# A change to a kernel

A Trainium2 kernel in raw Bass. Each change is traced through the code before it is run; then its result is given, and at the end why.

## The inputs

From the reference program:

~~~python
kernel_name = 'mk_conv_preact_d4_conv_nchw512_r4_4277fc'
~~~

The reference program's inputs, by name, type and shape:

~~~text
x: float32 [16, 128, 56, 56]
L0_conv_v_init: float32 [8, 16, 16]
L0_conv_weight: float32 [128, 1]
L0_conv_bias: float32 [128, 1]
L1_conv_dw_w: float32 [128, 1, 3, 3]
L1_conv_dw_b: float32 [128]
L1_conv_ln_g: float32 [128]
L1_conv_ln_b: float32 [128]
L1_conv_off_w: float32 [128, 288]
L1_conv_off_b: float32 [288]
L1_conv_mask_w: float32 [128, 144]
L1_conv_mask_b: float32 [144]
L1_conv_in_w: float32 [128, 128]
L1_conv_in_b: float32 [128]
L1_conv_out_w: float32 [128, 128]
L1_conv_out_b: float32 [128]
L2_conv_w_qkv: float32 [1536, 128]
L2_conv_window_tokens: float32 [128]
L2_conv_ln_w: float32 [32]
L2_conv_ln_b: float32 [32]
L2_conv_w_qk: float32 [1024, 512]
L2_conv_b_qk: float32 [1024]
L2_conv_w_out: float32 [128, 512]
L2_conv_b_out: float32 [128]
L3_conv_weight: float32 [128, 128, 3, 3]
L3_conv_bias: float32 [128]
L3_conv_mask_weight: float32 [128]
L3_conv_filter: float32 [128, 1]
~~~

## The kernel

This version passes the check below. Parts that the changes do not touch are left out, as marked.

~~~python
from contextlib import ExitStack
import concourse.bass as bass
from concourse import mybir
F32 = mybir.dt.float32
I32 = mybir.dt.int32
ALU = mybir.AluOpType
ACT = mybir.ActivationFunctionType
AX = mybir.AxisListType
N, C, H, W = 16, 128, 56, 56
PIX = H * W
GN_EPS = 1e-5
LN_EPS = 1e-5
# ... lines 13 to 15 left out
G1, P9, CG = 16, 9, 8
ROWS = 8
CHUNKS = H // ROWS
# ... lines 19 to 22 left out
T4 = 4
TY, TX, TR = 8, 14, 7
PT = TY * TX
IMGR, IMGC = TR + 4, T4 + 4
NH, DH, WS = 16, 32, 7
NWY = W // WS
NTOK = WS * WS + 1
PAIRS = NWY * NWY // 2
SLOT = 64
INNER = NH * DH
VD = DH + 1
SCALE = float(DH) ** -0.5
SHIFTS = 5
TAPS = SHIFTS * SHIFTS
RING = 2
OFFS = 3 * P9 * G1
HN = P9 * T4 * G1
N64 = T4 * G1
# ... lines 41 to 43 left out
GN0_AT, V1_AT, XP_AT, VAR_AT, BC_AT, OFF_AT = 2, 3, 8, 18, 20, 25
TWO = (CHUNKS + 1) // 2
DW_BLOCKS = (CHUNKS + 1) // 2
DW_SLOTS = (5, 5, 5) + (6, 6, 6) + (7, 7, 7) + (8, 8, 8) + (9, 9, 9) + (10, 10, 10) + (11, 11, 11) + (12, 12, 12) + (13, 13, 13) + (14, 14, 14) + (15, 15, 15) + (16, 16, 16)
CT_AT = {12: (0, 1), 13: (2, 3), 15: (4, 5), 17: (6,)}
TOK_Q, TURN_Q, Q2_Q, S2_Q, SOFT_Q, A2_Q, AGG_Q = 2, 6, (8, 10), 12, 15, 18, 20
GN_Q = AGG_Q + 17
CONV_Q = [GN_Q + 9 + j for j in range(3 * CHUNKS)]
# ... lines 52 to 58 stand in the diff
TINY = 1e-37
PRIME = 1
class Signal:
    def __init__(self, sem, per, prime):
        self.sem, self.per, self.prime = sem, per, prime
    def after(self, n):
        return n + self.prime
    def at(self, i, k=None):
        return i * self.per + (self.per if k is None else k) + self.prime
class Chain:
    def __init__(self, eng, sem):
        self.eng, self.sem, self.base, self.n = eng, sem, 0, 0
    def turn(self, i, per):
        if self.n:
            self.end()
        self.base, self.n, self.per = i * per, 0, per
    def end(self):
        assert self.per == self.n, (self.sem, self.per, self.n)
    def step(self, ins):
        self.mark(ins)
        self.settle()
# ... lines 80 to 84 left out
def build(nc, a):
    with ExitStack() as ctx:
# ... lines 87 to 106 left out
        b0, dwb, lng, lnb, outb, bout, cb, mw, filt, wtok = (cols[:, k:k + 1] for k in range(10))
# ... lines 108 to 124 left out
        neg1 = sb("neg1", [C, 1])
# ... lines 126 to 130 left out
        vp = sb("vp", [C, H + 2, W + 2])
        xa_rows = xa[:, :].rearrange("c (a y n) -> c y a n", a=TY, y=TR)
        xa_tile = xa[:, :].rearrange("c (a y b t) -> c y t a b", a=TY, y=TR, t=T4)
        xb_yx = xb[:, :].rearrange("c (h w) -> c h w", h=H)
        xb_rows = xb[:, :].rearrange("c (a y n) -> c y a n", a=TY, y=TR)
        xb_win = xb[:, :].rearrange("c (X i Y j) -> c X i Y j", X=NWY, i=WS, Y=NWY, j=WS)
        vp_in = vp[:, 1:H + 1, 1:W + 1]
        IMG = IMGR * IMGC * C
# ... lines 139 to 144 stand in the diff
        ARENA = G_AT + GAP
        arena = sb("arena", [C, ARENA])
        def carver(start=0):
# ... lines 148 to 154 left out
        cv = carver()
# ... lines 156 to 173 left out
        y1g = y1.rearrange("c (y t p) -> c y t p", y=TR, t=T4)
        cv = carver(CB_AT)
        om_later = cv(3 * HN)
        hat_later = cv(6 * HN).rearrange("p (a c n) -> p a c n", a=3, c=2)
        kw = [cv(TAPS * N64) for _ in range(2)]
# ... lines 179 to 184 stand in the diff
        hat_first = cv(6 * HN).rearrange("p (a c n) -> p a c n", a=3, c=2)
        om, hat = om_later, hat_later
        cv = carver(CB_AT + 3 * HN)
        my, dist, acc, part, at0 = cv(HN), cv(HN), cv(T4 * C), cv(T4 * C), cv(2 * P9 * T4)
# ... lines 189 to 191 left out
        cv = carver(CB_AT)
        e_sb = [cv(NH * SLOT).rearrange("p (o j) -> p o j", o=NH) for _ in range(2)]
        v_sb = [cv(NH * VD).rearrange("p (k d) -> p k d", k=NH) for _ in range(2)]
        xwb = [cv(NWY * SLOT).rearrange("p (w s) -> p w s", w=NWY) for _ in range(2)]
        cv = carver(CB_AT + HATS)
        qk = [cv(8 * QW).rearrange("p (m n) -> p m n", m=8) for _ in range(2)]
        ss = cv(NH * NTOK)
        et = [cv(NH * SLOT) for _ in range(2)]
        o_sb = [cv(INNER) for _ in range(2)]
        mxs = [cv(NH) for _ in range(2)]
        rec = [cv(NH) for _ in range(2)]
        cv = carver(G_AT)
        x1c = cv(PIX)
        var_rows, sd_rows = cv(CH), cv(CH)
        sdt = [cv(CH).rearrange("c (t p) -> c t p", t=T4) for _ in range(4)]
        x1c_tile = x1c.rearrange("c (a y b t) -> c y t a b", a=TY, y=TR, t=T4)
        cv = carver(G_AT)
# ... lines 209 to 213 left out
        cv = carver(G_AT)
# ... lines 215 to 220 left out
        cv = carver(G_AT)
        mk = cv(PIX).rearrange("p (h w) -> p h w", h=H)
        axy, rsum, rtmp = cv(2 * W), cv(2 * W), cv(2 * W)
        ps = ctx.enter_context(nc.psum_tensor("ps", [C, 8, 512], F32))
        wfd = nc.dram_tensor("windows_out", (NWY * NWY, NTOK, INNER), F32, kind="Internal").ap()
        signals = []
        def sig(name, per=1, prime=PRIME):
            signals.append(Signal(sem(name), per, prime))
            return signals[-1]
# ... lines 230 to 234 left out
        a_xt = [sig("a_xt0", 16), sig("a_xt1", 16)]
        a_gram = [sig("a_gram0"), sig("a_gram1")]
        a_cols, a_gm, a_var, a_sd = sig("a_cols"), sig("a_gm"), sig("a_var"), sig("a_sd")
        a_dr, a_scaled = sig("a_dr"), sig("a_scaled")
        c_d, c_p = sem("cov_dve"), sem("cov_pe")
        p_d, p_p = sig("pow_dve", POW_D), sig("pow_pe", POW_P)
        p_ls, p_sd = sig("pow_lambda"), sig("pow_sqrt")
        s_w0, s_cen, s_set = sem("w0_ready"), sem("centre_ready"), sem("set_up_done")
        s_zero = sem("image_zeroed")
        x_in, x_out = sig("x_in", 16), sig("x_out", 16 * CHUNKS)
        xb_s = sig("x_moved")
        l0_w, l0_p, l0_e = sig("l0_weights"), sig("l0_psum", CHUNKS), sig("l0_sbuf", CHUNKS)
        gn_st, gn_gm, gn_var, gn_sd, gn_ab = ([sig(f"gn{g}_{k}") for g in range(3)] for k in
                                              ("stats", "group", "var", "sd", "ab"))
        v1_in, v_t = sig("v1_in", CHUNKS), sig("v1_tiles", TR)
        xp_p, xp_s = sig("xproj_psum", TR), sig("xproj_sbuf", TR)
        cp_col, cp_img = sig("columns_copied", 2 * TY * 16), sig("rows_copied", 2 * 16)
        dw_d = sig("dw_taps", DW_BLOCKS)
        dw_p, dw_s = sig("dw_psum", CHUNKS), sig("dw_sbuf", CHUNKS)
# ... lines 254 to 261 stand in the diff
                                                              "res1_added"))
        nf_d, nf_p, nf_s, l1_s = sig("near_sbuf"), sig("near_psum"), sig("far_sbuf"), sig("l1_done")
# ... lines 264 to 266 left out
        l2_z, xw_s = sig("l2_zeroed", 5), sig("xwin", NWY)
        qk_p, qk_a, qk_d = sig("qk_psum", 8 * NWY), sig("qk_sbuf_act", 4 * NWY), sig("qk_sbuf_dve", 4 * NWY)
        s_p, s_s, v_p, v_s, ex_s = (sig(k, PAIRS) for k in ("s_psum", "s_shifted", "v_psum", "v_sbuf", "exps"))
        tr_p, tr_a, tr_d = sig("et_psum", 2 * PAIRS), sig("et_sbuf_act", PAIRS), sig("et_sbuf_dve", PAIRS)
        pv_p, o_s = sig("pv_psum", PAIRS), sig("o_sbuf", PAIRS)
        wf_out = [sig("wf_out0", 16 * PAIRS), sig("wf_out1", 16 * PAIRS)]
        wq_in, tok_in = sig("wqk2_loaded", 16), sig("tok_loaded", 32)
        (tk_v, tk_sd, tk_s, tk_g, gt_p, gt_s, q2_p, q2_s, s2_h, s2_p, s2_m, s2_e, a2_s, a2_p, a2_t) = (
            sig(k) for k in ("tok_var", "tok_sd", "tok_normed", "tok_gelu", "gft_psum", "gft_sbuf", "qk2_psum",
                             "qk2_sbuf", "s2_half", "s2_psum", "s2_shifted", "s2_exp", "a2_sbuf", "a2t_psum",
                             "a2t_sbuf"))
        wfs_in = [sig(f"wfs_loaded{u}", 32 * len(range(u, HALVES, 3))) for u in range(3)]
        ag_p, ag_s = sig("agg_psum", HALVES), sig("agg_sbuf", HALVES)
# ... lines 280 to 288 left out
        def alone(eng):
            eng.sem_inc(s_passed, 1)
# ... lines 291 to 302 left out
        def off_bank(c):
            return 6 if c else 4
        def offsets_of(c):
            return (om_later, hat_later) if c else (om_first, hat_first)
        @block.sync
        def _(sp):
# ... lines 309 to 328 left out
            def image_columns(n):
                sp.wait_ge(xp_s.sem, xp_s.at(n))
                for ty in range(TY):
                    p0 = ty * TX
                    sp.dma_start(img[p0 + 1:p0 + TX, 2:2 + TR, 0:2, :],
                                 img[p0:p0 + TX - 1, 2:2 + TR, T4:T4 + 2, :]).then_inc(cp_col.sem, 16)
                    sp.dma_start(img[p0:p0 + TX - 1, 2:2 + TR, 2 + T4:, :],
                                 img[p0 + 1:p0 + TX, 2:2 + TR, 2:4, :]).then_inc(cp_col.sem, 16)
            def image_rows(n):
                sp.wait_ge(cp_col.sem, cp_col.at(n))
                sp.dma_start(img[TX:PT, 0:2, :, :], img[0:PT - TX, TR:TR + 2, :, :]).then_inc(cp_img.sem, 16)
                sp.dma_start(img[0:PT - TX, 2 + TR:, :, :], img[TX:PT, 2:4, :, :]).then_inc(cp_img.sem, 16)
            def far_rows(n):
                with sp.If(is_far(sp, n)):
# ... lines 343 to 345 left out
                    for ty in range(TY):
# ... lines 347 to 350 left out
                        sp.dma_start(at0[own_tiles, 0:P9 * T4], a["c_places"][0:1, 0:P9 * T4].rearrange(
                            "a n -> (a n)").partition_broadcast(TX)).then_inc(f_t, 16)
                        sp.dma_start(at0[own_tiles, P9 * T4:], a["c_places"][ty * 2 * TR:ty * 2 * TR + 1, P9 * T4:].rearrange(
                            "a n -> (a n)").partition_broadcast(TX)).then_inc(f_t, 16)
                        sp.dma_start(first_x[own_tiles, :], a["c_places"].rearrange("(b k) n -> b k n", k=2 * T4)[
                            :, 0, P9 * T4 + T4:P9 * T4 + T4 + 1], allow_slow_non_contiguous=True).then_inc(f_t, 16)
# ... lines 357 to 362 left out
            def next_x(n):
                far_rows(n - 1)
                sp.wait_ge(of_p.sem, of_p.at(n - 1))
                load_x(n)
            def windows_out(i, s):
                sp.wait_ge(o_s.sem, o_s.at(i, s + 1))
                for wi in range(2):
                    w = 2 * s + wi
                    sp.dma_start(wfd[w:w + 1, :, :].rearrange("a n c -> (a n) c"),
                                 o_sb[s % 2][wi * SLOT:wi * SLOT + NTOK, :]).then_inc(wf_out[s % 2].sem, 16)
            def load_wqk2(i, n):
                sp.wait_ge(k_s.sem, k_s.at(n, 3))
# ... lines 375 to 425 left out
        def _(pool):
            for sg in signals:
                pool.sem_inc(sg.sem, sg.prime)
# ... lines 429 to 434 left out
            nc.gpsimd.memset(neg1[:, :], -1.0).then_inc(s_init, 1)
# ... lines 436 to 450 left out
            def zero_windows(i):
# ... lines 452 to 462 left out
                for u in range(2):
                    nc.gpsimd.memset(e_sb[u][:, :, NTOK:], 0.0).then_inc(l2_z.sem, 1)
# ... lines 465 to 470 left out
        def _(pe):
# ... lines 472 to 543 left out
            def taken(s, n):
                if s == GN0_AT:
                    pe.wait_ge(gn_var[0].sem, gn_var[0].at(n))
                elif XP_AT <= s < XP_AT + TWO:
                    pe.wait_ge(xp_s.sem, xp_s.at(n, min(2 * (s - XP_AT) + 2, TR)))
                elif s in CT_AT:
                    pe.wait_ge(dw_s.sem, dw_s.at(n, CT_AT[s][-1] + 1))
                elif s == VAR_AT:
                    pe.wait_ge(ln_d.sem, ln_d.at(n))
# ... lines 553 to 560 stand in the diff
            def in_bank4(s):
                return (0 <= s - XP_AT < TWO - 1 or s in CT_AT and len(CT_AT[s]) == 2 or 0 <= s - BC_AT < TWO - 1
                        or 0 <= s - OFF_AT < 2)
            def conv_row(k, bank, weights, dy):
                for dx in range(3):
                    tap = 3 * dy + dx
                    mm = nc.tensor.matmul(ps[:, bank, 0:CH], weights[:, tap, :],
                                          vp[:, ROWS * k + dy:ROWS * k + dy + ROWS, dx:dx + W],
                                          start=(tap == 0), stop=(tap == P9 - 1))
# ... lines 570 to 589 left out
            def before4(s, n):
# ... lines 591 to 594 left out
                elif BC_AT <= s < BC_AT + TWO:
                    spread_rows(n, 2 * (s - BC_AT) + 1, 4)
                else:
                    project_bias(0, 4)
                    project_tile(n, 0, 2 * (s - OFF_AT), 4).then_inc(of_p.sem, 1)
            def before5(s, n):
# ... lines 601 to 603 left out
                elif XP_AT <= s < XP_AT + TWO:
# ... lines 605 to 610 left out
                        mm = nc.tensor.matmul(ps[0:CHUNKS, 5, 0:CH], varsel[:, k, :], y1[:, k * CH:(k + 1) * CH],
                                              start=(k == 0), stop=(k == CHUNKS - 1))
                    mm.then_inc(ln_v.sem, 1)
                elif BC_AT <= s < BC_AT + TWO:
                    spread_rows(n, 2 * (s - BC_AT), 5)
                elif OFF_AT <= s < OFF_AT + 2:
                    pe.wait_ge(y1_g.sem, y1_g.at(n, 1))
                    project_bias(1, 5)
                    project_tile(n, 0, 2 * (s - OFF_AT) + 1, 5)
            def queries_keys(i, b, m):
                nc.tensor.matmul(ps[:, 5 - m % 2, 0:NWY * NTOK], wqk[:, m * C:(m + 1) * C], xwb[b % 2][:, :, 0:NTOK],
                                 start=True, stop=True).then_inc(qk_p.sem, 1)
            def values(i, s):
# ... lines 624 to 671 left out
            def windows(i, n):
# ... lines 673 to 695 left out
                for s in range(PAIRS):
# ... lines 697 to 722 left out
                    if n is not None and in_bank4(s):
                        if b < NWY:
                            pe.wait_ge(qk_d.sem, qk_d.at(i, 6 + s))
                        before4(s, n)
# ... lines 727 to 734 stand in the diff
                project_tile(n, c, 2 * half + 1, 7).then_inc(of_p.sem, 1)
            def sum_taps(n, c, dy):
                pe.wait_ge(pr_s.sem, pr_s.at(n, c * SHIFTS + dy + 1))
# ... lines 738 to 740 left out
                for dx in range(SHIFTS):
                    s = dy * SHIFTS + dx
                    half = slice(s % 2 * SLOT, (s % 2 + 1) * SLOT)
                    nc.tensor.matmul(ps[half, 3, :], ident[0:SLOT, 0:SLOT], prod[0:SLOT, ring(c, dy), dx, :],
                                     start=(s < 2), stop=(s >= TAPS - 2), skip_group_check=True)
                    mm = nc.tensor.matmul(ps[half, 4, :], ident[SLOT:PT, SLOT:], prod[SLOT:PT, ring(c, dy), dx, :],
# ... lines 747 to 839 left out
            def sample_tiles(n, i):
                pe.wait_ge(o_s.sem, o_s.at(n, 0))
                project(n, 1, 0)
# ... lines 843 to 852 stand in the diff
                            turn_sum(n, c - 1)
                        elif dy == 1:
                            if c + 1 == TR:
                                pe.wait_ge(nf_d.sem, nf_d.at(n))
                                nc.tensor.transpose(ps[0:1, 7, 0:PT], near[0:PT, NEAR:NEAR + 1], ident[0:PT, 0:PT]
# ... lines 858 to 864 stand in the diff
            def last_tiles(n):
                sum_taps(n, TR - 1, SHIFTS - 1)
# ... lines 867 to 872 left out
            def far_sample(n):
                with pe.If(is_far(pe, n)):
# ... lines 875 to 878 left out
                    with pe.Fori(0, TR) as c:
                        pe.wait_ge(f_a, c * 3 + 1)
                        for t in range(T4):
                            mm = nc.tensor.matmul(ps[0:PT, t, 0:OFFS], fc[:, t * PT:(t + 1) * PT], offw[:, :],
# ... lines 883 to 909 left out
        def _(act):
# ... lines 911 to 928 left out
            def whitened(n, k):
# ... lines 930 to 933 left out
                nc.scalar.activation(xa[:, k * CH:(k + 1) * CH], ps[:, 4 + k % 2, 0:CH], ACT.Identity,
                                     bias=b0c[:, bass.ds(n, 1)]).then_inc(l0_e.sem, 1)
            def before_first(s, n):
                if s == GN0_AT + 1:
                    group_sqrt(n, 0)
                elif s - 1 in CT_AT:
                    for k in CT_AT[s - 1]:
                        act.wait_ge(dw_p.sem, dw_p.at(n, k + 1))
                        nc.scalar.activation(x1c[:, k * CH:(k + 1) * CH], ps[:, 5 - k % 2, 0:CH], ACT.Identity, bias=dwbc)
                        nc.scalar.activation(y1[:, k * CH:(k + 1) * CH], ps[:, 5 - k % 2, 0:CH], ACT.Square, bias=dwbc
                                             ).then_inc(dw_s.sem, 1)
                elif s == VAR_AT + 1:
                    act.wait_ge(ln_v.sem, ln_v.at(n))
                    nc.scalar.activation(sd_rows[0:CHUNKS, :], ps[0:CHUNKS, 5, 0:CH], ACT.Sqrt, bias=eps_col[0:CHUNKS, :]
                                         ).then_inc(ln_d.sem, 1)
# ... lines 949 to 955 stand in the diff
                        act.wait_ge(gn_ab[0].sem, gn_ab[0].at(n))
                    for k in range(2 * (s - V1_AT), min(2 * (s - V1_AT) + 2, CHUNKS)):
                        rows = slice(k * ROWS, (k + 1) * ROWS)
                        nc.scalar.activation(vp_in[:, rows, :], xa[:, k * CH:(k + 1) * CH].rearrange("c (h w) -> c h w", w=W),
                                             ACT.Identity, bias=sm[:, 9:10], scale=sm[:, 8:9]).then_inc(v1_in.sem, 1)
                elif XP_AT - 1 <= s < XP_AT - 1 + TWO:
                    for k in range(2 * (s - (XP_AT - 1)), min(2 * (s - (XP_AT - 1)) + 2, TR)):
                        if k >= 4:
                            act.wait_ge(xp_p.sem, xp_p.at(n, k - 3))
# ... lines 965 to 975 stand in the diff
                if b >= 2:
                    act.wait_ge(v_p.sem, v_p.at(i, 4 * (b - 1)))
                x7 = xwb[b % 2]
                nc.scalar.activation(x7[:, :, 0:1].rearrange("c w s -> c (w s)"), ident[:, 0:NWY], ACT.Identity,
                                     bias=wtok, scale=0.0)
                nc.scalar.activation(x7[:, :, 1:NTOK].rearrange("c w (i j) -> c w i j", i=WS),
                                     xb_win[:, b].rearrange("c i Y j -> c Y i j"),
                                     ACT.Identity, bias=sm[:, 19:20], scale=sm[:, 18:19]).then_inc(xw_s.sem, 1)
            def queries_keys(i, b, m):
# ... lines 985 to 987 left out
                nc.scalar.activation(qk[b % 2][:, m, 0:NWY * NTOK], ps[:, 5, 0:NWY * NTOK], ACT.Copy).then_inc(qk_a.sem, 1)
            def values(i, s):
                act.wait_ge(v_p.sem, v_p.at(i, s + 1))
                act.wait_ge(pv_p.sem, pv_p.at(i, s - 1 if s >= 2 else 0))
                nc.scalar.activation(v_sb[s % 2][:, :, 0:DH], ps[:, 4, :].rearrange("p (k d) -> p k d", k=NH), ACT.Copy
# ... lines 993 to 999 left out
            def turned(i, s):
                act.wait_ge(tr_p.sem, tr_p.at(i, 2 * s + 1))
                act.wait_ge(pv_p.sem, pv_p.at(i, s - 1 if s >= 2 else 0))
                nc.scalar.activation(et[s % 2][:, 0:512], ps[:, 4, :], ACT.Copy).then_inc(tr_a.sem, 1)
# ... lines 1004 to 1038 left out
                        before_last(s, n)
            def by_half(v, half):
                return v.rearrange("p (q t g) -> p q t g", t=T4, g=G1)[:, :, 2 * half:2 * half + 2, :]
# ... lines 1042 to 1066 stand in the diff
                if c == 0:
                    for u in range(2):
                        act.wait_ge(wf_out[u].sem, wf_out[u].at(n, 0))
                else:
                    act.wait_ge(dc_p.sem, dc_p.at(n, c))
                nc.scalar.activation(total[:, 0, :], ps[:, 3, :], ACT.Copy)
                nc.scalar.activation(total[:, 1, :], ps[:, 4, :], ACT.Copy).then_inc(sum_s.sem, 1)
            def turned_sum(n, c):
                act.wait_ge(dc_p.sem, dc_p.at(n, c + 1))
                act.wait_ge(oo_p.sem, oo_p.at(n, c))
                nc.scalar.activation(dc.rearrange("c (p t) -> c p t", t=T4),
                                     ps[:, 5, 0:T4 * PT].rearrange("c (t p) -> c p t", t=T4), ACT.Copy
                                     ).then_inc(dc_s.sem, 1)
            def sampled(n, c):
                act.wait_ge(oo_p.sem, oo_p.at(n, c + 1))
                nc.scalar.activation(xa_rows[:, c], ps[:, 5, 0:CH].rearrange("c (a n) -> c a n", a=TY), ACT.Identity,
                                     bias=outb).then_inc(rs_s.sem, 1)
            def after_windows(i, q):
                if q == TOK_Q + 1:
                    act.wait_ge(tk_v.sem, tk_v.at(i))
                    nc.scalar.activation(t8[2], t8[1], ACT.Sqrt, bias=eps_col[:, :], scale=1.0 / DH).then_inc(tk_sd.sem, 1)
                elif q == TOK_Q + 3:
                    act.wait_ge(tk_s.sem, tk_s.at(i))
                    nc.scalar.activation(tok, tok, ACT.Gelu).then_inc(tk_g.sem, 1)
# ... lines 1091 to 1095 left out
                elif q == Q2_Q[1] + 1:
                    act.wait_ge(q2_p.sem, q2_p.at(i))
                    for m in range(8):
                        ins = nc.scalar.activation(qk2[:, m, :], ps[:, 2, m * SLOT:(m + 1) * SLOT], ACT.Identity,
                                                   bias=bqk[:, m:m + 1])
                    ins.then_inc(q2_s.sem, 1)
                elif q == SOFT_Q + 1:
                    act.wait_ge(s2_m.sem, s2_m.at(i))
                    nc.scalar.activation(s2, s2, ACT.Exp, scale=SCALE).then_inc(s2_e.sem, 1)
# ... lines 1105 to 1110 left out
                elif q == GN_Q + 3:
                    act.wait_ge(gn_ab[2].sem, gn_ab[2].at(i))
                    nc.scalar.activation(vp_in, xb_yx, ACT.Identity, bias=sm[:, 29:30], scale=sm[:, 28:29]
                                         ).then_inc(v3_s.sem, 1)
                elif q == GN_Q + 8:
                    act.wait_ge(mk_s.sem, mk_s.at(i))
                    for k in range(CHUNKS):
                        rows = slice(k * ROWS, (k + 1) * ROWS)
                        nc.scalar.activation(vp_in[:, rows, :], mk[:, rows, :], ACT.Relu).then_inc(rl_s.sem, 1)
# ... lines 1120 to 1122 left out
            def aggregated(i, h):
# ... lines 1124 to 1126 left out
                if h % 2 == 0:
                    act.wait_ge(y2_p.sem, y2_p.at(i, h // 2))
                nc.scalar.activation(ag[:, :, at:at + count * SLOT].rearrange("p (h k) n -> p h k n", h=2),
# ... lines 1130 to 1136 stand in the diff
                            taps_sum(n, c - 1)
                        elif c and dy == 1:
# ... lines 1139 to 1150 stand in the diff
                taps_sum(n, TR - 1)
                turned_sum(n, TR - 1)
                sampled(n, TR - 1)
# ... lines 1154 to 1156 left out
            def far_sample(n):
                with act.If(is_far(act, n)):
                    with act.Fori(0, TR) as c:
                        act.wait_ge(f_d, c * 3 + 1)
                        nc.scalar.activation(fc, y1g[:, bass.ds(c, 1)].rearrange("c y t p -> c (y t p)"), ACT.Copy
                                             ).then_inc(f_a, 1)
                        act.wait_ge(f_d, c * 3 + 2)
                        nc.scalar.activation(om[0:PT, 2 * HN:], om[0:PT, 2 * HN:], ACT.Exp).then_inc(f_a, 1)
                        act.wait_ge(f_p, c * 3 + 2)
                        nc.scalar.activation(dc.rearrange("c (p t) -> c p t", t=T4),
                                             ps[:, 4, 0:T4 * PT].rearrange("c (t p) -> c p t", t=T4), ACT.Copy
# ... lines 1168 to 1185 left out
        def _(dve):
# ... lines 1187 to 1242 left out
            with dve.Fori(0, L) as j:
# ... lines 1244 to 1249 left out
                V.tensor_reduce(it[:, 0:1], junk, AX.X, ALU.add).then_inc(p_d.sem, 1)
# ... lines 1251 to 1303 left out
            dve.sem_inc(s_w0, 1)
# ... lines 1305 to 1309 left out
            ownp, ownm, ownb, owne = Chain(dve, d_pre), Chain(dve, d_main), Chain(dve, d_blk), Chain(dve, d_end)
# ... lines 1311 to 1329 left out
            def sample_anywhere(n):
                chunk, rows, pixel = Chain(dve, f_o), Chain(dve, f_oy), Chain(dve, f_ox)
                n64 = N64
                logits, by_tap = om[0:PT, 2 * HN:], "p (q n) -> p q n"
                dve.wait_ge(rs_s.sem, rs_s.at(n))
                alone(dve)
                dve.sem_inc(f_go, 1)
# ... lines 1337 to 1342 left out
                with dve.Fori(0, TR) as c:
                    chunk.turn(c, 13)
                    chunk.step(V.memset(acc[0:PT, :], 0.0))
                    dve.sem_inc(f_d, 1)
# ... lines 1347 to 1363 left out
                    dve.sem_inc(f_d, 1)
# ... lines 1365 to 1372 left out
                    with dve.Fori(0, H) as y:
# ... lines 1374 to 1381 left out
                        for xh in range(2):
# ... lines 1383 to 1401 left out
                            dve.sem_inc(f_used, 1)
                    dve.sem_inc(f_d, 1)
                    dve.wait_ge(f_p, c * 3 + 3)
                    xv = xa[:, :].rearrange("c (a y n) -> c y a n", a=TY, y=TR)[:, bass.ds(c, 1)].rearrange(
                        "c y a n -> c (y a) n")
                    ins = V.scalar_tensor_tensor(xv, ps[:, 5, 0:CH].rearrange("c (a n) -> c a n", a=TY), outb, xv,
# ... lines 1408 to 1417 left out
            by_tap = "p (q n) -> p q n"
            def per_pixel(v):
# ... lines 1420 to 1439 stand in the diff
                logits = logits_of(c)
                ownm.settle()
                ownm.mark(V.tensor_tensor(logits.rearrange(by_tap, q=P9), logits.rearrange(by_tap, q=P9),
                                          per_pixel(rx1), ALU.mult))
            def rows_by_mask(n, c):
                logits, hat = logits_of(c), offsets_of(c)[1]
                dve.wait_ge(ht_s.sem, ht_s.at(n, 2 * c + 2))
                ownm.settle()
                ownm.mark(V.tensor_tensor(hat[0:PT, :, 1, :], hat[0:PT, :, 1, :],
# ... lines 1449 to 1459 stand in the diff
                    dve.wait_ge(k_z.sem, k_z.at(n, c + 1))
                for aa in range(3):
                    k5 = kw[c % 2][0:PT, :].rearrange("p (y x n) -> p x y n", y=5, x=5)[:, aa:aa + 3, bb:bb + 3, :]
                    ins = V.tensor_tensor(k5, k5, tt[0:PT, aa * HN:(aa + 1) * HN].rearrange(
                        "p (x y n) -> p x y n", x=3, y=3), ALU.add)
                    if aa == 2:
                        ins.then_inc(k_s.sem, 1)
                    else:
                        ownm.step(ins)
            def multiply(n, c, dy):
                turn = c * SHIFTS + dy
                if turn >= RING:
                    dve.wait_ge(pr_u.sem, pr_u.at(n, turn + 1 - RING))
                if dy < 3:
                    dve.wait_ge(k_s.sem, k_s.at(n, 3 * c + dy + 1))
                taps = kw[c % 2][0:PT, dy * SHIFTS * N64:(dy + 1) * SHIFTS * N64].rearrange(
# ... lines 1476 to 1478 left out
                V.tensor_tensor(prod[0:PT, ring(c, dy), :, :].rearrange("p k (n e) -> p k n e", e=CG),
                                taps.to_broadcast([PT, SHIFTS, N64, CG]), for_taps, ALU.mult).then_inc(pr_s.sem, 1)
# ... lines 1481 to 1490 left out
            def before_first(s, n):
# ... lines 1492 to 1503 left out
                elif XP_AT < s <= XP_AT + TWO:
                    for k in range(2 * (s - 1 - XP_AT), min(2 * (s - XP_AT), TR)):
                        dve.wait_ge(xp_p.sem, xp_p.at(n, k + 1))
                        V.tensor_tensor(img[0:PT, 2 + k, 2:2 + T4, :],
                                        ps[0:PT, 5 - k % 2, :].rearrange("p (t c) -> p t c", t=T4),
                                        inb_row[:, :].rearrange("p (a c) -> p a c", a=1).to_broadcast([PT, T4, C]),
                                        ALU.add).then_inc(xp_s.sem, 1)
                elif BC_AT < s <= BC_AT + TWO:
                    for k in range(2 * (s - 1 - BC_AT), min(2 * (s - BC_AT), CHUNKS)):
# ... lines 1513 to 1523 stand in the diff
                dy, dx = tap // 3, tap % 3
                acc = x1c[:, ks[0] * CH:(ks[-1] + 1) * CH].rearrange("c (h w) -> c h w", w=W)
                around = vp[:, ROWS * ks[0] + dy:ROWS * (ks[-1] + 1) + dy, dx:dx + W]
# ... lines 1527 to 1531 left out
                if tap == P9 - 1:
# ... lines 1533 to 1538 left out
            def before_last(s, n):
                if s == GN0_AT + 1:
                    group_scale(ownp, n, 0)
# ... lines 1542 to 1547 stand in the diff
                elif s == OFF_AT + 4:
                    rows_by_mask(n, 0)
                elif OFF_AT + 5 <= s < OFF_AT + 7:
                    by_row(n, 0, s - (OFF_AT + 5))
            def queries_keys(i, b, m):
# ... lines 1553 to 1555 left out
                V.tensor_copy(qk[b % 2][:, m, 0:NWY * NTOK], ps[:, 4, 0:NWY * NTOK]).then_inc(qk_d.sem, 1)
            def shift(i, s):
                u = s % 2
                dve.wait_ge(s_p.sem, s_p.at(i, s + 1))
                sv = ps[:, 0:4, 0:4 * NTOK].rearrange("p r (m j) -> p r m j", m=4)
                ownb.step(V.tensor_reduce(mxs[u].rearrange("p (r m) -> p r m", r=4), sv, AX.X, ALU.max))
                dve.wait_ge(ex_s.sem, ex_s.at(i, s))
                V.tensor_tensor(ss.rearrange("p (r m j) -> p r m j", r=4, m=4), sv,
                                mxs[u].rearrange("p (r m a) -> p r m a", r=4, a=1).to_broadcast(
                                    [C, 4, 4, NTOK]), ALU.subtract).then_inc(s_s.sem, 1)
# ... lines 1566 to 1569 left out
            def normalise(i, s):
# ... lines 1571 to 1576 left out
                V.tensor_tensor(o_sb[u].rearrange("p (a h d) -> p a h d", a=2, h=8), pv[:, :, :, 0:DH],
                                rv.to_broadcast([C, 2, 8, DH]), ALU.mult).then_inc(o_s.sem, 1)
            def windows(i, n):
# ... lines 1580 to 1584 left out
                dve.sem_inc(l1_s.sem, 1)
# ... lines 1586 to 1618 left out
            def after_windows(i, q):
                if q == TOK_Q:
# ... lines 1621 to 1626 left out
                    V.tensor_reduce(t8[1], per_head(tok2), AX.X, ALU.add).then_inc(tk_v.sem, 1)
# ... lines 1628 to 1635 left out
                elif q == SOFT_Q:
# ... lines 1637 to 1639 left out
                    V.tensor_tensor(s2.rearrange("p (b k w) -> p b k w", b=2, k=4), sv,
                                    t8[4].rearrange("p (b k a) -> p b k a", b=2, a=1).to_broadcast([C, 2, 4, SLOT]),
                                    ALU.subtract).then_inc(s2_m.sem, 1)
# ... lines 1643 to 1649 left out
                elif 0 <= q - AGG_Q - 4 < 2 * WS and (q - AGG_Q) % 2 == 0:
# ... lines 1651 to 1655 left out
                    dve.sem_inc(y2_s.sem, 1)
# ... lines 1657 to 1702 left out
            def sample_tiles(n, i):
                dve.wait_ge(cp_img.sem, cp_img.at(n))
                alone(dve)
                for c in range(TR):
                    ahead = c + 1 < TR
                    for dy in range(SHIFTS):
                        s = c * SHIFTS + dy
                        multiply(n, c, dy)
                        if dy == 0:
# ... lines 1712 to 1719 stand in the diff
                            V.tensor_reduce(near[0:PT, NEAR:NEAR + 1], near[0:PT, 0:NEAR], AX.X, ALU.add).then_inc(nf_d.sem, 1)
                        if not ahead and dy == 2:
                            dve.wait_ge(nf_p.sem, nf_p.at(n))
# ... lines 1723 to 1731 stand in the diff
                            by_row(n, c + 1, 1)
            def rest(i):
                for q in range(2 * TR * SHIFTS):
# ... lines 1735 to 1802 left out
~~~

## The check

Each version is built for the chip and then run in the instruction-level simulator with its race detector on. The run must end, and the outputs must be finite and agree with the reference within bounds. A version can fail by a data race, a semaphore race, a deadlock, NaN or inf, wrong values, a read of memory that it has not written, or a refusal by the build. The simulator fills memory that was never written with NaN and refuses most reads of bytes that still belong to an earlier tile.

## Change 1, to the kernel above

~~~diff
--- before.py
+++ after.py
@@ -52,7 +52,7 @@
 ADD_Q = [min(at + 4, 2 * TR * SHIFTS - 7 + k) for k, at in enumerate(CONV_Q[2::3])]
 DVE_A, DVE_COV, DVE_POW = 20, 12, 22
 ACT_MAIN = 14
-DVE_PRE, DVE_MAIN, DVE_BLK, DVE_END = 6 + 8 * DW_BLOCKS, 112, 69, 46
+DVE_PRE, DVE_MAIN, DVE_BLK, DVE_END = 6 + 8 * DW_BLOCKS, 105, 69, 46
 def dw_first(s):
     return sum(1 for at in DW_SLOTS if at < s)
 MAGIC = 12582912.0
@@ -139,6 +139,7 @@
         QW = NWY * NTOK + SLOT - NTOK
         HATS = 9 * HN
         BLOCK_B = 2 * 8 * QW + NH * NTOK + 2 * NH * SLOT + 2 * INNER + 4 * NH
+        BLOCK_B += 960
         CB_AT, Y1_AT = IMG + PIX, IMG
         G_AT = CB_AT + HATS + BLOCK_B
         GAP = 4 * 2 * INNER + 1792
@@ -179,6 +180,7 @@
         prod = cv(RING * SHIFTS * T4 * C).rearrange("p (u k n) -> p u k n", u=RING, k=SHIFTS)
         total = cv(2 * T4 * C).rearrange("p (r n) -> p r n", r=2)
         dc = cv(T4 * PT)
+        terms = cv(3 * HN)
         mx1, sx1, rx1 = (sb(f"softmax_{k}", [C, N64])[:, :] for k in ("max", "sum", "over_sum"))
         cv = carver(G_AT)
         om_first = cv(3 * HN)
@@ -254,8 +256,8 @@
         ln_v, ln_d, ln_r = sig("ln_var"), sig("ln_sd"), sig("ln_rows")
         bc_p, ln_y = sig("rows_psum", CHUNKS), sig("ln_normed", CHUNKS)
         y1_g = sig("gelu_tiles", TR)
-        of_p, of_s = sig("off_psum", 2 * TR), sig("mask_shifted", 2 * TR)
-        of_h, mk_e, ht_s = (sig(k, 2 * TR) for k in ("off_read", "mask_exp", "hats"))
+        of_p, of_c, of_h, ht_s = (sig(k, 2 * TR) for k in ("off_psum", "off_copied", "off_read", "hats"))
+        ms_s, mk_e, rw_s = (sig(k, TR) for k in ("mask_shifted", "mask_exp", "mask_in_hats"))
         k_z, k_s = sig("taps_zeroed", TR), sig("tap_rows_built", 3 * TR)
         pr_s, pr_u = sig("prod_ready", SHIFTS * TR), sig("prod_used", SHIFTS * TR)
         sum_s, dc_p, dc_s, oo_p, rs_s = (sig(k, TR) for k in ("sum_sbuf", "sum_turned", "dc_sbuf", "out1_psum",
@@ -553,8 +555,7 @@
                 elif BC_AT <= s < BC_AT + TWO:
                     pe.wait_ge(ln_y.sem, ln_y.at(n, min(2 * (s - BC_AT) + 2, CHUNKS)))
                 elif OFF_AT <= s < OFF_AT + 2:
-                    pe.wait_ge(of_h.sem, of_h.at(n, s - OFF_AT + 1))
-                    pe.wait_ge(of_s.sem, of_s.at(n, s - OFF_AT + 1))
+                    pe.wait_ge(of_c.sem, of_c.at(n, s - OFF_AT + 1))
             def in_bank5(s):
                 return (s in (GN0_AT, VAR_AT) or 0 <= s - XP_AT < TWO or s in CT_AT or 0 <= s - BC_AT < TWO
                         or 0 <= s - OFF_AT < 2)
@@ -727,8 +728,7 @@
                 weigh(i, PAIRS - 1)
             def project(n, c, half):
                 pe.wait_ge(y1_g.sem, y1_g.at(n, c + 1))
-                pe.wait_ge(of_h.sem, of_h.at(n, 2 * c + half))
-                pe.wait_ge(of_s.sem, of_s.at(n, 2 * c + half))
+                pe.wait_ge(of_c.sem, of_c.at(n, 2 * c + half))
                 project_bias(0, 6)
                 project_bias(1, 7)
                 project_tile(n, c, 2 * half, 6)
@@ -843,10 +843,10 @@
                 for c in range(TR):
                     for dy in range(SHIFTS):
                         s = c * SHIFTS + dy
+                        if dy == 0 and c + 1 < TR:
+                            project(n, c + 1, 1)
                         if s < TR * SHIFTS - 1:
                             sum_taps(n, c, dy)
-                        if dy == 1 and c + 1 < TR:
-                            project(n, c + 1, 1)
                         if i is not None:
                             after_windows(i, 2 * s)
                         if dy == 0 and c:
@@ -858,7 +858,7 @@
                                                     ).then_inc(nf_p.sem, 1)
                             if c:
                                 project_out(n, c - 1)
-                        elif dy == 3 and c + 2 < TR:
+                        elif dy == 4 and c + 2 < TR:
                             project(n, c + 2, 0)
                         if i is not None:
                             after_windows(i, 2 * s + 1)
@@ -949,7 +949,9 @@
                 elif OFF_AT < s <= OFF_AT + 2:
                     if s == OFF_AT + 1:
                         own.turn(n, ACT_MAIN)
-                    read_offsets(n, 0, s - 1 - OFF_AT)
+                    copy_offsets(n, 0, s - 1 - OFF_AT)
+                elif s == OFF_AT + 3:
+                    exp_mask(n, 0)
             def before_last(s, n):
                 if V1_AT <= s < V1_AT + TWO:
                     if s == V1_AT:
@@ -965,11 +967,10 @@
                         nc.scalar.activation(sdt[k % 4].rearrange("c t (a b) -> c t a b", a=TY), xa_tile[:, k], ACT.Identity,
                                              bias=sm[:, 9:10], scale=sm[:, 8:9]).then_inc(v_t.sem, 1)
                 elif OFF_AT < s <= OFF_AT + 2:
-                    exp_mask(n, 0, s - 1 - OFF_AT)
                     hats(n, 0, s - 1 - OFF_AT)
-                elif s == BC_AT + TWO:
-                    act.wait_ge(ln_y.sem, ln_y.at(n))
-                    for y in range(TR):
+                elif BC_AT < s <= BC_AT + TWO:
+                    act.wait_ge(ln_y.sem, ln_y.at(n, min(2 * (s - BC_AT), TR)))
+                    for y in range(2 * (s - 1 - BC_AT), min(2 * (s - BC_AT), TR)):
                         nc.scalar.activation(y1g[:, y].rearrange("c t (a b) -> c t a b", a=TY), x1c_tile[:, y], ACT.Gelu,
                                              bias=lnb, scale=lng).then_inc(y1_g.sem, 1)
             def gather(i, b):
@@ -1042,25 +1043,29 @@
             def hats_of(n, c, half):
                 hat = offsets_of(c)[1]
                 return [by_half(hat[0:PT, k, :, :].rearrange("p c n -> p (c n)"), half) for k in range(3)]
-            def read_offsets(n, c, half):
-                h = hats_of(n, c, half)
-                act.wait_ge(of_s.sem, of_s.at(n, 2 * c + half + 1))
-                if c == 0:
+            def copy_offsets(n, c, half):
+                act.wait_ge(of_p.sem, of_p.at(n, 2 * c + half + 1))
+                if c:
+                    act.wait_ge(rw_s.sem, rw_s.at(n, c))
+                else:
                     act.wait_ge(y1_g.sem, y1_g.at(n))
+                nc.scalar.activation(by_half(offsets_of(c)[0][0:PT, :], half),
+                                     ps[0:PT, off_bank(c):off_bank(c) + 2, 0:OFFS].rearrange("p t (q g) -> p q t g", g=G1),
+                                     ACT.Copy).then_inc(of_c.sem, 1)
+            def hats(n, c, half):
+                h, offs = hats_of(n, c, half), by_half(offsets_of(c)[0][0:PT, 0:2 * HN], half)
+                act.wait_ge(of_c.sem, of_c.at(n, 2 * c + half + 1))
                 act.wait_ge(k_s.sem, k_s.at(n, 3 * c))
-                offs = ps[0:PT, off_bank(c):off_bank(c) + 2, 0:2 * P9 * G1].rearrange("p t (q g) -> p q t g", g=G1)
                 nc.scalar.activation(h[1], offs, ACT.Abs)
                 nc.scalar.activation(h[2], offs, ACT.Relu)
                 nc.scalar.activation(h[0], offs, ACT.Relu, scale=-1.0).then_inc(of_h.sem, 1)
-            def hats(n, c, half):
-                h, om = hats_of(n, c, half), offsets_of(c)[0]
                 act.wait_ge(of_h.sem, of_h.at(n, 2 * c + half + 1))
-                own.step(nc.scalar.activation(by_half(om[0:PT, 0:2 * HN], half), h[1], ACT.Relu, bias=neg1[0:PT, :],
+                own.step(nc.scalar.activation(offs, h[1], ACT.Relu, bias=neg1[0:PT, :],
                                               accum_out=near[0:PT, 2 * c + half:2 * c + half + 1]))
                 nc.scalar.activation(h[1], h[1], ACT.Copy, scale=-1.0, bias=1.0).then_inc(ht_s.sem, 1)
-            def exp_mask(n, c, half):
-                logits = by_half(offsets_of(c)[0][0:PT, 2 * HN:], half)
-                act.wait_ge(of_s.sem, of_s.at(n, 2 * c + half + 1))
+            def exp_mask(n, c):
+                logits = offsets_of(c)[0][0:PT, 2 * HN:]
+                act.wait_ge(ms_s.sem, ms_s.at(n, c + 1))
                 nc.scalar.activation(logits, logits, ACT.Exp).then_inc(mk_e.sem, 1)
             def taps_sum(n, c):
                 act.wait_ge(pr_u.sem, pr_u.at(n, (c + 1) * SHIFTS))
@@ -1130,7 +1135,9 @@
                                      ps[:, 0:2, :].rearrange("p h (k n) -> p h k n", k=2)[:, :, :, 0:count * SLOT], ACT.Copy
                                      ).then_inc(ag_s.sem, 1)
             def sample_tiles(n, i):
+                copy_offsets(n, 1, 0)
                 for c in range(TR):
+                    ahead = c + 1 < TR
                     for dy in range(SHIFTS):
                         s = c * SHIFTS + dy
                         if c and dy == 0:
@@ -1139,12 +1146,16 @@
                             turned_sum(n, c - 1)
                         elif c and dy == 2:
                             sampled(n, c - 1)
+                        if ahead and dy == 0:
+                            copy_offsets(n, c + 1, 1)
+                        elif ahead and dy == 2:
+                            exp_mask(n, c + 1)
                         if i is not None:
                             after_windows(i, 2 * s)
-                        if c + 1 < TR and dy in (0, 2):
-                            exp_mask(n, c + 1, dy // 2)
-                            read_offsets(n, c + 1, dy // 2)
-                            hats(n, c + 1, dy // 2)
+                        if ahead and dy < 2:
+                            hats(n, c + 1, dy)
+                        elif c + 2 < TR and dy == 4:
+                            copy_offsets(n, c + 2, 0)
                         if i is not None:
                             after_windows(i, 2 * s + 1)
             def last_tiles(n):
@@ -1420,20 +1431,15 @@
                 return v[0:PT, :].rearrange("p (a n) -> p a n", a=1).to_broadcast([PT, P9, N64])
             def logits_of(c):
                 return offsets_of(c)[0][0:PT, 2 * HN:]
-            def shift_mask(n, c, half):
-                dve.wait_ge(of_p.sem, of_p.at(n, 2 * c + half + 1))
-                dve.wait_ge(k_s.sem, k_s.at(n, 3 * c))
-                in_psum = ps[0:PT, off_bank(c):off_bank(c) + 2, 2 * P9 * G1:OFFS]
-                mx = mx1[0:PT, half * N64 // 2:(half + 1) * N64 // 2]
-                ownm.step(V.tensor_reduce(mx.rearrange("p (t g) -> p t g", t=2),
-                                          in_psum.rearrange("p t (q g) -> p t g q", g=G1), AX.X, ALU.max))
-                V.tensor_tensor(logits_of(c).rearrange("p (q t g) -> p q t g", t=T4, g=G1)[:, :, 2 * half:2 * half + 2, :],
-                                in_psum.rearrange("p t (q g) -> p q t g", g=G1),
-                                mx.rearrange("p (a t g) -> p a t g", a=1, t=2).to_broadcast([PT, P9, 2, G1]), ALU.subtract
-                                ).then_inc(of_s.sem, 1)
+            def shift_mask(n, c):
+                logits = logits_of(c)
+                dve.wait_ge(of_c.sem, of_c.at(n, 2 * c + 2))
+                ownm.step(V.tensor_reduce(mx1[0:PT, :], logits.rearrange("p (q n) -> p n q", q=P9), AX.X, ALU.max))
+                V.tensor_tensor(logits.rearrange(by_tap, q=P9), logits.rearrange(by_tap, q=P9), per_pixel(mx1), ALU.subtract
+                                ).then_inc(ms_s.sem, 1)
             def sum_mask(n, c):
                 logits = logits_of(c)
-                dve.wait_ge(mk_e.sem, mk_e.at(n, 2 * c + 2))
+                dve.wait_ge(mk_e.sem, mk_e.at(n, c + 1))
                 ownm.step(V.tensor_reduce(sx1[0:PT, :], logits.rearrange("p (q n) -> p n q", q=P9), AX.X, ALU.add))
                 ownm.mark(V.reciprocal(rx1[0:PT, :], sx1[0:PT, :]))
             def norm_mask(n, c):
@@ -1449,11 +1455,12 @@
                                           logits.rearrange("p (a n) -> p a n", a=1).to_broadcast([PT, 3, HN]),
                                           ALU.mult))
             def by_row(n, c, bb):
-                tt, hat = offsets_of(c)
+                tt, hat = terms if c else om_first, offsets_of(c)[1]
                 if bb:
                     dve.wait_ge(k_s.sem, k_s.at(n, 3 * c + bb))
                 else:
                     ownm.settle()
+                    dve.sem_inc(rw_s.sem, 1)
                 ownm.step(V.tensor_tensor(tt[0:PT, :].rearrange("p (a n) -> p a n", a=3), hat[0:PT, :, 0, :],
                                           hat[0:PT, bb, 1:2, :].to_broadcast([PT, 3, HN]), ALU.mult))
                 if bb == 0:
@@ -1513,11 +1520,6 @@
                         dve.wait_ge(bc_p.sem, bc_p.at(n, k + 1))
                         xk = x1c[:, k * CH:(k + 1) * CH]
                         V.tensor_tensor(xk, xk, ps[:, 5 - k % 2, 0:CH], ALU.mult).then_inc(ln_y.sem, 1)
-                elif OFF_AT < s <= OFF_AT + 2:
-                    if s == OFF_AT + 1:
-                        ownm.turn(n, DVE_MAIN)
-                        dve.wait_ge(y1_g.sem, y1_g.at(n))
-                    shift_mask(n, 0, s - 1 - OFF_AT)
             def depthwise(n, j):
                 b, tap = j // P9, j % P9
                 ks = dw_block(b)
@@ -1542,6 +1544,9 @@
                 elif s == VAR_AT + 1:
                     dve.wait_ge(ln_d.sem, ln_d.at(n))
                     V.reciprocal(var_rows[0:CHUNKS, :], sd_rows[0:CHUNKS, :]).then_inc(ln_r.sem, 1)
+                elif s == OFF_AT + 2:
+                    ownm.turn(n, DVE_MAIN)
+                    shift_mask(n, 0)
                 elif s == OFF_AT + 3:
                     sum_mask(n, 0)
                     norm_mask(n, 0)
@@ -1712,8 +1717,8 @@
                             by_row(n, c, 2)
                         if i is not None:
                             after_windows(i, 2 * s)
-                        if ahead and dy in (0, 2):
-                            shift_mask(n, c + 1, dy // 2)
+                        if ahead and dy == 1:
+                            shift_mask(n, c + 1)
                         if c and dy == 3:
                             sampled_stats(ownm, n, c - 1)
                         if not ahead and dy == 0:
@@ -1723,9 +1728,10 @@
                             far_flag(n)
                         if i is not None:
                             after_windows(i, 2 * s + 1)
-                        if ahead and dy == 3:
+                        if ahead and dy == 2:
                             sum_mask(n, c + 1)
                             norm_mask(n, c + 1)
+                        elif ahead and dy == 3:
                             rows_by_mask(n, c + 1)
                             by_row(n, c + 1, 0)
                         elif ahead and dy == 4:
~~~

### Trace

1. The diff, in order.
   - `DVE_MAIN` goes from 112 to 105.
   - `BLOCK_B += 960` moves `G_AT` and grows the arena.
   - `terms = cv(3 * HN)` is a new scratch after `dc`.
   - Signals: `of_s` goes. `of_c` (2*TR), `ms_s`, `rw_s` and `mk_e` (TR each) come in or are resized.
   - PE `taken` and `project` wait on `of_c` alone. `project(c+1, 1)` moves to dy 0 and `project(c+2, 0)` to dy 4.
   - ACT `copy_offsets` moves PSUM banks 4/5 or 6/7 into `om`. `hats` reads from SBUF and `exp_mask` is per tile.
   - ACT Gelu: the single block at `s == BC_AT + TWO` is spread over slots 21 to 24 with partial `ln_y` waits. It touches `x1c`, `y1` and `y1_g`.
   - DVE `shift_mask` works per tile in SBUF. `by_row` uses `terms` for c > 0 and increments `rw_s`. Call slots move.

2. Count of `ownm`. The old `shift_mask` made one `ownm.step` per half, 14 per image. The new one makes one per tile, 7. No other `ownm` call changes, and 112 - 7 = 105. On ACT, `hats` still makes one `own.step` per half, 7 * 2 = 14 = `ACT_MAIN`. Both counts agree.

3. Space from `CB_AT`, in floats. HN = 9*4*16 = 576. `om_later` plus `hat_later` take 5184, `kw` 3200, `prod` 5120, `total` 1024, `dc` 448, `terms` 1728: 16704. The room is HATS 5184 plus BLOCK_B. BLOCK_B = 6624 + 800 + 2048 + 1024 + 64 = 10560, and 11520 with the 960. The sum is 16704, an exact fit below `G_AT`. The arena grows by 3840 bytes per partition; the full SBUF total cannot be formed because other tensors are left out.

4. Does `terms` meet live window data? Relative to `CB_AT`, `terms` is [14976, 16704) and `o_sb` is [14656, 15680), read by the `windows_out` DMAs. The first write is `by_row(n, 1, 0)` at c=0, dy=3. By then DVE has run `after_windows(i, 2)`, which works on the token tile. Its load would have to follow the window outputs, but the lines with that load and its wait are left out. No fault is shown by the printed lines. `mxs` and `rec` are also under `terms`; their last DVE use is in the window phase, long before and with settled steps between.

5. `om_later` life. `copy_offsets(n, c, ...)` for c >= 1 waits `rw_s.at(n, c)`, met by the `by_row(.., 0)` of tiles 0 to c-1. That increment follows `ownm.settle()`, after `rows_by_mask` has finished with the logits. Later `by_row` writes go to `terms`, so `om_later` is free. The offsets part was last touched by ACT's own `own.step`. For tile 1, `om_later` covers `e_sb`; `of_p.at(n, 3)` comes from PE after `o_s.at(n, 0)`, so its transposes are over. Closed.

6. Shapes of the copy. `by_half` of 3*HN gives [PT, 27, 2, 16]. The PSUM side is 2 banks by 432 = 27*16, rearranged to [PT, 27, 2, 16]. Logits are q = 18..26, which is `2 * HN:`. ACT may read PSUM and write SBUF. Closed.

7. Deadlock in the pipeline? For c=0: ACT `copy_offsets(1, 0)` needs `of_p` 3 (PE's first project) and `rw_s` 1 (DVE at OFF_AT+5). PE `project(1, 1)` at dy 0 needs `of_c` 3, which is that copy. ACT `copy_offsets(1, 1)` needs `of_p` 4. `hats(1, 0)` needs `k_s` 3, from DVE's `by_row(0, 2)` at dy 0. DVE `shift_mask(1)` at dy 1 needs `of_c` 4, ACT's `exp_mask(1)` at dy 2 needs `ms_s` 2, and `sum_mask` at the end of dy 2 needs `mk_e` 2. Middle trip c=3: PE `project(5, 0)` at dy 4 needs `of_c` 10, given by ACT at dy 0; `copy_offsets(5, 0)` needs `rw_s` 5, given by DVE at dy 3. Last trip c=6 starts nothing ahead. No cycle appears.

8. Tile 0 slots, OFF_AT = 25. ACT copies at `before_first` of 26 and 27; `taken` holds PE off banks 4/5 until `of_c` 1 and 2. DVE `shift_mask(n, 0)` in slot 27 waits `of_c` 2; `exp_mask` is at 28 and `sum_mask` in `before_last` of 28. `om_first` lies over `x1c`; the c == 0 branch waits `y1_g.at(n)`. Closed.

9. The Gelu loop. TWO = 4 and BC_AT = 20. At s=21 ACT waits `ln_y.at(n, 2)` and runs y = 0, 1; at s=22 `ln_y` 4 and y = 2, 3; at s=23 `ln_y` 6 and y = 4, 5; at s=24 `ln_y` 7 and y = 6. Is index y a chunk of the same rows that `ln_y` counts?
   - DVE, per chunk k: `xk = x1c[:, k * CH:(k + 1) * CH]`, then `V.tensor_tensor(xk, xk, ps[...], ALU.mult).then_inc(ln_y.sem, 1)`. Chunk k is image rows 8k to 8k+7.
   - ACT reads `x1c_tile[:, y]`, with `x1c_tile` = `"c (a y b t) -> c y t a b", a=TY, y=TR`, a = 8 slowest. Index y names image rows 7a + y for a = 0..7.
   
   For y=0 these are rows 0, 7, 14, 21, 28, 35, 42, 49, in chunks 0, 0, 1, 2, 3, 4, 5, 6. After `ln_y` 2 only rows 0 to 15 are scaled. Rows 21 and 28 are written in place by DVE in slot 22, and row 49 (chunk 6) in slot 24.

10. Does anything else order that read against those writes? DVE's chunk 2 waits `bc_p.at(n, 3)`, from PE's `spread_rows`. PE's `taken` waits `ln_y`, a DVE signal. `y1_g` is awaited by PE's `before5` only at OFF_AT = 25 and by ACT itself. So no printed wait of the LayerNorm chain ties DVE's chunk 2 to ACT's y=0 Gelu. The first image has no window stage to add accidental order. The Trainium skill's overview page says the engines run in parallel and unsynchronised access to the same memory is a real hazard; only semaphores order them. Thus ACT's read of `x1c` rows 21 to 49 races with DVE's in-place multiply. The old code waited `ln_y.at(n)`, all seven chunks, before any y.

11. Value side. If ACT reads first, Gelu gets rows without the reciprocal-deviation factor, so values would also be wrong. At y = 2, 3 (rows to 52, with `ln_y` 4) and y = 4, 5 (rows to 54, with `ln_y` 6) the same holds for fewer chunks. Only y = 6 is fully covered.

12. Weighing. Counts, space, shapes, the copy chain and the tile pipeline hold on the printed lines; the order of `terms` against `o_sb` rests on left-out lines. The partial `ln_y` wait is a definite missing order on the first image, in slots 21 to 23. The race detector should report it before the wrong outputs reach a comparison. The forecast is a data race on `x1c` between ACT's Gelu and DVE's multiply.

Verdict before the run: it fails with a data race (chance of passing: 3 in 100).

### Result

The version failed with a data race.

~~~text
RaceCondition: Single-core race (core 0)
WRITE(arena) without proper synchronization with prior op READ(arena) which is Activation instruction #70, but this WRITE is only synchronized with Activation instructions through #69.
Prior Instruction I-11472 : ACT Activation wait:S[ln_normed]>=3 out=[dt.float32@arena_set+11264:[[36992, 128], [1, 448]]] in=[dt.float32@arena_set+31104:[[36992, 128], [1, 4], [392, 8], [4, 14]], dt.float32@cols_set+3:[[32, 128], [1, 1]], dt.float32@cols_set+2:[[32, 128], [1, 1]], 0] func=ActivationFunctionType.Gelu  update:S[gelu_tiles]++1
Current Instruction I-13891 : DVE TensorTensor wait:S[rows_psum]>=4 out=[dt.float32@arena_set+32000:[[36992, 128], [1, 448]]] in=[dt.float32@arena_set+32000:[[36992, 128], [1, 448]], dt.float32@ps_set+2560:[[4096, 128], [1, 448]]] op=AluOpType.mult  update:S[ln_normed]++1
~~~

## Trying a fix

Steps 9 and 10 found this. ACT's `ln_normed>=3` is `ln_y` 2 plus the prime. Its tile-0 read starts at 31104, and DVE's write at 32000 is chunk 2. The repair waits for all seven chunks, at `BC_AT + TWO`, because an earlier full wait could block ACT.

~~~diff
--- before.py
+++ after.py
@@ -969,7 +969,7 @@
                 elif OFF_AT < s <= OFF_AT + 2:
                     hats(n, 0, s - 1 - OFF_AT)
-                elif BC_AT < s <= BC_AT + TWO:
-                    act.wait_ge(ln_y.sem, ln_y.at(n, min(2 * (s - BC_AT), TR)))
-                    for y in range(2 * (s - 1 - BC_AT), min(2 * (s - BC_AT), TR)):
+                elif s == BC_AT + TWO:
+                    act.wait_ge(ln_y.sem, ln_y.at(n))
+                    for y in range(TR):
                         nc.scalar.activation(y1g[:, y].rearrange("c t (a b) -> c t a b", a=TY), x1c_tile[:, y], ACT.Gelu,
                                              bias=lnb, scale=lng).then_inc(y1_g.sem, 1)
~~~

DVE raises the seventh `ln_y` in `before_first` of slot 24, and ACT now waits for it in `before_last` of that slot, so every strided read follows every scaling. Seven `y1_g` increments remain and no space changes. The remaining risk is a fault that the race hid, above all `terms` over `o_sb`, whose order likely comes from the token load after the window outputs. The rest of the tile pipeline traces clean, so a pass is likely. Chance of passing: 88 in 100.

The patched version passed the check.

The run confirms that the full `ln_y` wait removes the race, and shows no fault behind it; the patched version was not run on a chip. The patch cures the fault. It adds no surplus order, since each `x1c_tile[:, y]` reaches row 49 or later, in chunk 6. It gives up the spreading of the Gelu over slots 21 to 24. The try's remark that the token load orders `terms` is a guess at left-out lines, marked likely.

## Why change 1 failed

A strided read must be ordered after the write of every chunk that holds one of its rows; a count of fewer than all seven chunks does not cover a tile that takes one row from each band of seven. The rule comes from the message and from the Trainium skill's overview: engines order each other only through semaphores. Before the change `act.wait_ge(ln_y.sem, ln_y.at(n))` stood in front of all tiles. A chip could be harmed: ACT could apply Gelu to rows lacking their factor (not run).

The trace in hindsight. The forecast was right, and step 9 decided it. Step 10 has a false detail: "awaited by PE's `before5` only at OFF_AT = 25". The condition `OFF_AT <= s < OFF_AT + 2` waits at 25 and 26, and `project` waits `y1_g` as well; none of these orders DVE's multiply. For the same reason step 1 is loose where it says that `project` waits on `of_c` alone: its `y1_g` wait stays. Step 4 rests on left-out lines, and step 10's remark on the first image partly does. Slots 22 and 23 (step 12) follow from the code, not from the message. The patched version keeps `terms` and the 960 floats and passed, so the check found no fault in what step 4 left open; the lines that order `terms` after the reads of `o_sb` are still not shown.

To carry over. When one wait for a whole stage is split into partial waits, map the consumer's strided index to the producer's chunks in actual rows, and check that each early read touches only chunks already counted.
